# A change to a kernel

A Trainium2 kernel in raw Bass. Each change is traced through the code before it is run; then its result is given, and at the end why.

## The inputs

From the reference program:

~~~python
kernel_name = 'mk_early_fusion_embed_d1_tok_img768_r4_56ce98'
~~~

The reference program's inputs, by name, type and shape:

~~~text
x: float32 [8, 3, 96, 96]
x_txt: int32 [8, 128]
mask_BS_i1_0: int32 [8, 128]
L0_tok_conv_w: float32 [192, 3, 16, 16]
L0_tok_conv_b: float32 [192]
L0_tok_pos_table: float32 [1024, 192]
L0_txt_emb_word: float32 [8000, 192]
L0_txt_emb_pos: float32 [1024, 192]
L0_txt_emb_ln_s: float32 [192]
L0_txt_emb_ln_b: float32 [192]
L0_txt_Wq: float32 [4, 192, 192]
L0_txt_bq: float32 [4, 192]
L0_txt_Wk: float32 [4, 192, 192]
L0_txt_bk: float32 [4, 192]
L0_txt_Wv: float32 [4, 192, 192]
L0_txt_bv: float32 [4, 192]
L0_txt_Wo: float32 [4, 192, 192]
L0_txt_bo: float32 [4, 192]
L0_txt_ln1_s: float32 [4, 192]
L0_txt_ln1_b: float32 [4, 192]
L0_txt_W1: float32 [4, 192, 768]
L0_txt_b1: float32 [4, 768]
L0_txt_W2: float32 [4, 768, 192]
L0_txt_b2: float32 [4, 192]
L0_txt_ln2_s: float32 [4, 192]
L0_txt_ln2_b: float32 [4, 192]
L0_attn_w_q: float32 [192, 192]
L0_attn_w_k: float32 [192, 192]
L0_attn_w_v: float32 [192, 192]
L0_attn_w_o: float32 [192, 192]
L0_attn_b_o: float32 [192]
L0_ffn_in_weight: float32 [768, 192]
L0_ffn_in_bias: float32 [768]
L0_ffn_out_weight: float32 [768, 192]
~~~

## The kernel

This version passes the check below. Parts that the changes do not touch are left out, as marked.

~~~python
from contextlib import ExitStack
import numpy as np
import concourse.bass as bass
from concourse import mybir
F32 = mybir.dt.float32
F32R = mybir.dt.float32r
I32 = mybir.dt.int32
U32 = mybir.dt.uint32
ALU = mybir.AluOpType
ACT = mybir.ActivationFunctionType
AX_X = mybir.AxisListType.X
B, T, D, H, HD, L, FF = 8, 128, 192, 12, 16, 4, 768
# ... lines 13 to 15 left out
NH = N // 2
KT, KD = 2, 96
# ... lines 18 to 23 left out
PAIRS = B // 2
STEPS = L * PAIRS
# ... lines 26 to 35 left out
def program(nc, a_, out):
    ctx = ExitStack()
    with ctx:
        def sb(name, shape, dt=F32):
            return ctx.enter_context(nc.sbuf_tensor(name, shape, dt))
        def sem(name):
            return ctx.enter_context(nc.semaphore(name))
# ... lines 43 to 45 left out
        qkv_dram = [nc.dram_tensor(f"{n}_dram", (B, N * D), F32, kind="Internal").ap() for n in "qkv"]
# ... lines 47 to 51 left out
        wqkv = sb("wqkv", [KD + 1, KT, 2 * QKP + D])
        wo = sb("wo", [KD + 1, KT, D])
        w1 = sb("w1", [KD + 1, KT, FF])
# ... lines 55 to 58 left out
        jwqkv = sb("jwqkv", [KD, KT, 3 * D])
        jwo = sb("jwo", [KD + 1, KT, D])
        jw1 = sb("jw1", [KD + 1, KT, FF])
# ... lines 62 to 77 left out
        hid = sb("hid", [128, STEPS + PAIRS, 2, D])
# ... lines 79 to 86 left out
        hT = sb("hT", [KD + 1, KT, 2 * T])
# ... lines 88 to 100 left out
        aT = sb("aT", [KD + 1, KT, 2 * T])
# ... lines 102 to 107 left out
        h1T = sb("h1T", [KD + 1, KT, 2 * T])
# ... lines 109 to 118 left out
        xn = [sb(f"xn{i}", [NH, 2, D]) for i in range(2)]
        xT = [sb(f"xT{i}", [KD, KT, 2 * NH]) for i in range(2)]
        qkv = [sb(f"qkv{i}", [NH, 2, D]) for i in range(6)]
# ... lines 122 to 124 left out
        jva = sb("jva", [NH, 2, H, VA])
        jq_hi, jqT = (q_[:].rearrange("p g t -> p (g t)")[0:JR * PADH, 0:JG * 2 * NH].rearrange("p (g t) -> p g t", g=JG) for q_ in (q_hi, qT))
        jk_hi, jk_lo = (k_[:].rearrange("p g u r t -> p (g u r t)")[0:JR * PADH, 0:JG * JR * 2 * NH]
                        .rearrange("p (g r t) -> p g r t", g=JG, r=JR) for k_ in (k_hi, k_lo))
        jps = [p_[:].rearrange("p r t -> p (r t)")[0:NH, 0:JR * 2 * NH].rearrange("p (r t) -> p r t", r=JR) for p_ in ps[0:4]]
        jpT = [p_[:].rearrange("p r t -> p (r t)")[0:NH, 0:JR * 2 * NH].rearrange("p (r k t) -> p r k t", r=JR, k=2) for p_ in pT]
        zeros = sb("zeros", [NH, HD])
        jmx = sb("jmx", [NH, JS, JR])
        jrden = sb("jrden", [NH, 2, H])
        jatt = sb("jatt", [NH, 2, D])
        jaT = aT[:, :, 0:2 * NH]
        jz1 = sb("jz1", [NH, 2, D])
        jn1 = sb("jn1", [NH, 2, D])
        jx1T = h1T[:, :, 0:2 * NH]
        jf = f[:, :, 0:2 * NH]
        jout = sb("jout", [NH, 2, D])
        bank = [ctx.enter_context(nc.psum_tensor(f"bank{i}", [128, 512], F32)) for i in range(8)]
# ... lines 142 to 147 stand in the diff
        s_words = sems("s_words_loaded", PAIRS)
        dma_w = {n: sem(f"s_dma_{n}") for n in ("wqkv", "wo", "ln1", "w1", "w2", "ln2")}
        ok_w = {n: sem(f"s_ok_{n}") for n in ("wqkv", "wo", "ln1", "w1", "w2", "ln2")}
        s_ident, s_vset, s_pset = sem("s_ident"), sem("s_vector_constants"), sem("s_pool_constants")
        s_ids_step, s_rows = sem("s_ids_step"), sem("s_rows_ready")
        s_e = sems("s_embedding_step", 5)
        s_img_ps = sems("s_img_psum", 2)
        s_evar, s_erstd = sem("s_evar"), sem("s_erstd")
        s_mask0, s_band, s_mask_ok = sem("s_mask0"), sem("s_band"), sem("s_mask_ready")
        s_img = [sem(f"s_img_ready{i}") for i in range(2)]
        s_img_out, s_img_stored = sem("s_img_out"), sem("s_img_stored")
        s_hid = sem("s_hid_ready")
        s_pair_in, s_hT_ps, s_hT = sem("s_pair_in"), sem("s_hT_psum"), sem("s_hT")
        s_qk_ps, s_kh, s_qk = sem("s_qk_psum"), sem("s_qk_high"), sem("s_qk_split")
        def qk(s, hg):
            return HG * s + hg + 1
        s_v_ps, s_va = sem("s_v_psum"), sem("s_va")
# ... lines 165 to 175 left out
        s_x = sem("s_x_loaded")
        s_xn, s_xT_ps, s_xT = sems("s_xn", 2), sems("s_xT_psum", 2), sems("s_xT", 2)
        s_xst, s_xmv, s_xve, s_xrs = sems("s_xst", 2), sems("s_xmv", 2), sems("s_xve", 2), sems("s_xrs", 2)
        s_qkv_ps, s_qkv_sb = sem("s_qkv_psum"), sem("s_qkv_sbuf")
        def sixth(n, i):
            return 6 * n + i + 1
        s_qkv_stored = sems("s_qkv_stored", 6)
        s_heads = [sem(f"s_{n}_heads_loaded") for n in "qkv"]
        s_stored = sem("s_result_stored")
        j_qdup, j_kdup, j_va = sem("j_q_doubled"), sem("j_k_doubled"), sem("j_values")
        j_qT_ps, j_kT_ps, j_qh, j_qT, j_kh, j_kl = (sem(f"j_{n}") for n in (
# ... lines 187 to 200 left out
        def _(sp):
# ... lines 202 to 212 left out
            before = {"ln2": PAIRS, "w2": 1}
            def load(name, l):
# ... lines 215 to 217 left out
                elif name in ("ln1", "ln2"):
                    src = a_[name][bass.ds(l, 1)].rearrange("o a d -> (o a) d").partition_broadcast(128)
                    sp.dma_start({"ln1": ln1, "ln2": ln2}[name][:], src).then_inc(dma_w[name], 16)
                else:
                    dst = {"wqkv": wqkv, "wo": wo, "w1": w1}[name]
                    sp.dma_start(dst[:], a_[name][bass.ds(l, 1)].rearrange("o p k d -> (o p) k d")).then_inc(dma_w[name], 16)
            for name, _ in weights:
                load(name, 0)
            for name, _ in weights:
                sp.wait_ge(dma_w[name], 32 if name == "w2" else 16)
                sp.sem_inc(ok_w[name], PAIRS)
# ... lines 229 to 237 left out
            with sp.Fori(1, L) as l:
                for name, last_use in weights:
                    sp.wait_ge(last_use, PAIRS * l + before.get(name, 0))
                    load(name, l)
                    sp.wait_ge(dma_w[name], (l + 1) * (32 if name == "w2" else 16))
                    sp.sem_inc(ok_w[name], PAIRS)
            def to_joined(p):
# ... lines 245 to 248 left out
                for b in (2 * p, 2 * p + 1):
                    sp.dma_start(x[:, b], joined[b].rearrange("(p u) d -> p u d", u=2)).then_inc(s_x, 16)
                sp.wait_ge(s_x, 32 * p + 32)
            def store_qkv(p):
                for u in range(2):
                    for j in range(3):
                        sp.wait_ge(s_qkv_sb, sixth(p, 3 * u + j))
                        sp.dma_start(qkv_dram[j][2 * p + u].rearrange("(p c) -> p c", c=2 * D),
                                     qkv[3 * u + j][:].rearrange("p u d -> p (u d)")).then_inc(s_qkv_stored[3 * u + j], 16)
            def load_heads(b):
                for j in range(3):
                    src = qkv_dram[j][bass.ds(b, 1), :].rearrange("o (h p c) -> p (o h) c", h=H, c=2 * HD)
                    sp.dma_start(raw[j].rearrange("p h u d -> p h (u d)"), src).then_inc(s_heads[j], 16)
            to_joined(0)
            to_joined(1)
            store_qkv(0)
            to_joined(2)
            store_qkv(1)
            to_joined(3)
            sp.wait_ge(s_z[1], STEPS + 1)
            for i in range(3):
# ... lines 270 to 284 stand in the diff
                sp.dma_start(out[bass.ds(b - 1, 1)].rearrange("o (p u) d -> p (o u) d", u=2), jout[:]).then_inc(s_stored, 16)
            for b in range(B - 2, B):
                sp.wait_ge(j_out, b + 2)
                sp.dma_start(out[b].rearrange("(p u) d -> p u d", u=2), jout[:]).then_inc(s_stored, 16)
            sp.wait_ge(s_stored, 16 * B)
        @block.gpsimd
        def _(pool):
            g = nc.gpsimd
            pool.wait_ge(s_rows, 1)
            for b in range(B):
                g.indirect_dma_start(words[:, b, :], None, a_["emb_word"],
                                     bass.IndirectOffsetOnAxis(ap=rows[:, b:b + 1].bitcast(U32), axis=0)
                                     ).then_inc(s_words[b // 2], 16)
            g.memset(k_hi[:].bitcast(F32), 0.0)
            g.memset(k_lo[:].bitcast(F32), 0.0)
            g.memset(eps[:, 0, :], EPS_TXT)
            g.memset(eps[:, 1, :], EPS_JOINT)
# ... lines 302 to 309 left out
            for p in range(PAIRS):
# ... lines 311 to 316 left out
            def stage(s):
                pool.wait_ge(s_hid, s + 1)
                if not isinstance(s, int) or s > 0:
# ... lines 320 to 326 left out
            def centre_steps(s, lo, hi):
                for i in range(lo, hi):
# ... lines 329 to 337 left out
            def step(s, first=False, second=False, last=False):
# ... lines 339 to 342 left out
                if not first and not second:
# ... lines 344 to 349 left out
                if not last and (not isinstance(s, int) or s + 2 < STEPS):
                    stage(s + 2)
            stage(0)
            stage(1)
            centre_steps(0, 0, 2)
            step(0, first=True)
            step(1, second=True)
            with pool.Fori(2, STEPS - 1) as s:
                step(s)
            step(STEPS - 1, last=True)
            def x_rstd(p):
                for u in range(2):
                    pool.wait_ge(s_xmv[u], p + 1)
                    g.tensor_tensor(xve[u][:], xmv[u][:, :, 1], eps[0:NH, 1, :], ALU.add).then_inc(s_xve[u], 1)
                    pool.wait_ge(s_xve[u], p + 1)
                    g.tensor_tensor(xrs[u][:], xve[u][:], neg_half[0:NH, 0:2], ALU.pow).then_inc(s_xrs[u], 1)
            x_rstd(0)
            rstd(0, STEPS)
# ... lines 368 to 379 stand in the diff
                    if not first:
                        pool.wait_ge(used, 2 * b)
                    for u in range(2):
                        twice = raw[j][:, :, u, :].unsqueeze(2).to_broadcast([NH, H, 2, HD])
                        i = g.tensor_tensor(pad[:, u], twice, zeros[:].unsqueeze(1).unsqueeze(1).to_broadcast([NH, H, 2, HD]), ALU.add)
                    i.then_inc(done, 1)
            def values(b, first):
                pool.wait_ge(s_heads[2], 16 * b + 16)
                if not first:
                    pool.wait_ge(j_pv, JS * b)
                g.tensor_tensor(jva[:, :, :, 0:HD].rearrange("p u h d -> p h u d"), raw[2],
                                zeros[:].unsqueeze(1).unsqueeze(1).to_broadcast([NH, H, 2, HD]), ALU.add).then_inc(j_va, 1)
            def j_rstd(y):
                pool.wait_ge(j_mv, y + 1)
                g.tensor_tensor(xve[0][:], xmv[0][:, :, 1], eps[0:NH, 1, :], ALU.add).then_inc(j_ve, 1)
                pool.wait_ge(j_ve, y + 1)
# ... lines 396 to 401 stand in the diff
                j_rstd(b - 1)
                doubled(b + 1, False)
                values(b + 1, False)
            j_rstd(B - 2)
            j_rstd(B - 1)
        @block.scalar
        def _(act):
            a = nc.scalar
            def qk_high(s, hg, first):
                act.wait_ge(s_qk_ps, qk(s, hg))
                if not first:
                    act.wait_ge(s_score, group(s - 1, 2 * hg + 1))
                ps_ = M_BANK[QK_AT[hg]]
                a.activation(q_hi[:, hg, :], ps_[:, 0:2 * T], ACT.Copy)
                for r in range(R):
                    rows_ = slice(PADH * r, PADH * r + PADH)
                    i = a.activation(k_hi[rows_, hg, :, r, :], ps_[rows_, 2 * T:4 * T].rearrange("p (u t) -> p u t", u=2), ACT.Copy)
                i.then_inc(s_kh, 1)
            def values(s, first):
# ... lines 421 to 423 left out
                a.activation(va[:, :, :, 0:HD], M_BANK[2][:, 0:2 * D].rearrange("p (u h d) -> p u h d", u=2, h=H), ACT.Copy).then_inc(s_va, 1)
            def transposed_attention(y, first):
# ... lines 426 to 428 left out
                a.activation(aT[0:KD, :, :], M_BANK[1][0:KD, :].rearrange("p (k t) -> p k t", k=KT), ACT.Copy).then_inc(s_aT, 1)
            def gelu(y, c, first=False):
# ... lines 431 to 433 left out
                a.activation(f[:, 2 * c:2 * c + 2, :], M_BANK[UP_AT[c]][:, :].rearrange("p (c t) -> p c t", c=2), ACT.Gelu).then_inc(s_gelu[c], 1)
# ... lines 435 to 437 left out
            def prob_T(s, i, first):
# ... lines 439 to 443 left out
                a.activation(pT[i % 2][:], T_BANK[i % 2][:, :].rearrange("p (r t) -> p r t", r=R), ACT.Copy).then_inc(s_pT, 1)
            def step(s, first, second=False, last=False):
                if not first:
                    transposed_attention(s - 1, second)
# ... lines 448 to 456 left out
                if not first:
                    gelu(s - 1, 0, second)
# ... lines 459 to 464 left out
                    qk_high(s + 1, 1, False)
                prob_T(s, 5, first)
                if not first:
                    gelu(s - 1, 2)
                if not last:
                    prob(s + 1, 0)
                    qk_high(s + 1, 2, False)
                    values(s + 1, False)
            act.wait_ge(s_vset, 1)
            act.wait_ge(s_pset, 1)
            for hg in range(HG):
                qk_high(0, hg, True)
            prob(0, 0)
            values(0, True)
            step(0, True)
            step(1, False, second=True)
            with act.Fori(2, STEPS - 1) as s:
# ... lines 482 to 500 stand in the diff
                    act.wait_ge(j_wo_ps, y)
                a.activation(jaT[0:KD, :, :], M_BANK[2][0:KD, 0:4 * NH].rearrange("p (k t) -> p k t", k=KT), ACT.Copy).then_inc(j_aT, 1)
            def j_q_high(b, first):
                for c in range(2):
                    act.wait_ge(j_qT_ps, half_of(b, c))
                    if c == 0 and not first:
                        act.wait_ge(j_score, nth(b - 1, JS - 1))
                    a.activation(jq_hi[:, 2 * c:2 * c + 2, :], M_BANK[JQ_AT[c]][0:JR * PADH, 0:4 * NH].rearrange("p (g t) -> p g t", g=2),
                                 ACT.Copy).then_inc(j_qh, 1)
            def j_k_high(b, c):
                act.wait_ge(j_kT_ps, half_of(b, c))
                for r in range(JR):
                    rows_ = slice(PADH * r, PADH * r + PADH)
                    i = a.activation(jk_hi[rows_, 2 * c:2 * c + 2, r, :], M_BANK[JK_AT[c]][rows_, 0:4 * NH].rearrange("p (g t) -> p g t", g=2), ACT.Copy)
                i.then_inc(j_kh, 1)
            def j_prob(b, i):
                act.wait_ge(j_centred, nth(b, i))
                a.activation(jps[i % 4], jps[i % 4], ACT.Exp, scale=SCALE).then_inc(j_prob_s, 1)
            def j_prob_T(b, i, first):
                act.wait_ge(j_pT_ps, nth(b, i))
                if i >= 2 or not first:
                    act.wait_ge(j_pv, JS * b + i - 1)
                a.activation(jpT[i % 2], T_BANK[i % 2][0:NH, 0:JR * 2 * NH].rearrange("p (r k t) -> p r k t", r=JR, k=2), ACT.Copy).then_inc(j_pT, 1)
            def j_gelu_of(y, c, first=False):
                act.wait_ge(j_up[c], y + 1)
                if c == 0 and not first:
                    act.wait_ge(j_down, y)
                a.activation(jf[:, 3 * c:3 * c + 3, :], M_BANK[JUP_AT[c]][:, 0:6 * NH].rearrange("p (c t) -> p c t", c=3), ACT.Gelu).then_inc(j_gelu[c], 1)
# ... lines 529 to 548 stand in the diff
                j_prob(b, 7)
                if not last:
                    j_k_high(b + 1, 0)
                j_prob_T(b, 6, first)
                if not last:
                    j_k_high(b + 1, 1)
                j_prob_T(b, 7, first)
                if not last:
                    j_prob(b + 1, 0)
            act.wait_ge(s_pset, 3)
            j_q_high(0, True)
            j_k_high(0, 0)
            j_k_high(0, 1)
            j_prob(0, 0)
            j_step(0, True)
            j_step(1, False, second=True)
            with act.Fori(2, B - 1) as b:
                j_step(b, False)
            j_step(B - 1, False, last=True)
            j_transposed_attention(B - 1, False)
            j_gelu_of(B - 1, 0)
            j_gelu_of(B - 1, 1)
        @block.vector
        def _(dve):
# ... lines 573 to 576 left out
            for t_ in (hT, aT, h1T):
                i = v.memset(t_[KD:KD + 1, :, :], 1.0)
# ... lines 579 to 588 left out
            for p in range(PAIRS):
# ... lines 590 to 613 left out
            for c in range(2):
                dve.wait_ge(s_img_ps[c], 1)
                v.tensor_tensor(img[:, 2 * c:2 * c + 2, :], bank[c][0:IP, 0:2 * D].rearrange("p (c d) -> p c d", c=2),
                                img_pos[:].unsqueeze(1).to_broadcast([IP, 2, D]), ALU.add).then_inc(s_img[c], 1)
            def hT_copy(s, first):
# ... lines 619 to 621 left out
                v.tensor_copy(hT[0:KD, :, :], M_BANK[2][0:KD, :].rearrange("p (k t) -> p k t", k=KT)).then_inc(s_hT, 1)
            def qk_split(s, hg):
                ps_ = M_BANK[QK_AT[hg]]
# ... lines 625 to 676 left out
            def divided_and_shifted(w, y, ln, dst, done):
# ... lines 678 to 680 left out
                for u in range(2):
                    i = v.scalar_tensor_tensor(dst(u), n_[:, u, :], rs[w][:, u:u + 1], ln[:, 1, :], ALU.mult, ALU.add)
                i.then_inc(done, 1)
            def first_sum(y):
                dve.wait_ge(s_wo_ps, y + 1)
                residual_stats(0, y, M_BANK[2], hid[:, bass.ds(y, 1), :, :].rearrange("p o u d -> p (o u) d"))
# ... lines 687 to 692 left out
            def h1T_copy(y, first):
# ... lines 694 to 696 left out
                v.tensor_copy(h1T[0:KD, :, :], M_BANK[1][0:KD, :].rearrange("p (k t) -> p k t", k=KT)).then_inc(s_h1T, 1)
            def second_sum(y):
                dve.wait_ge(s_down, y + 1)
                dve.wait_ge(s_h1b, y + 1)
                residual_stats(1, y, M_BANK[0], h1b[:])
            def second_norm(y):
                centred_and_scaled(1, y, ln2)
                divided_and_shifted(1, y, ln2, lambda u: hid[:, bass.ds(y + PAIRS, 1), u, :].rearrange("p o d -> p (o d)"), s_hid)
            def step(s, first, second=False, last=False):
                mask_and_max(s, 2, first)
                mask_and_max(s, 3, first)
                if not first:
                    first_sum(s - 1)
                    first_norm(s - 1, second)
                mask_and_max(s, 4, first)
                if not first and not second:
                    second_sum(s - 2)
                if not first:
                    h1T_copy(s - 1, second)
# ... lines 716 to 719 left out
                if not first and not second:
# ... lines 721 to 725 left out
                else:
                    for u in range(2):
                        x_stats(u, u, 0)
                normalise(s, first)
                if not last:
                    mask_and_max(s + 1, 1, False)
                    qk_split(s + 1, 2)
            def x_stats(u, b, n):
                for h in range(2):
                    i = v.bn_stats(xst[u][:, h, :], x[:, bass.ds(b, 1), h, :].rearrange("p o d -> p (o d)"))
                i.then_inc(s_xst[u], 1)
                dve.wait_ge(s_xst[u], n + 1)
                v.memset(tick[:], 0.0)
                for h in range(2):
                    i = v.bn_aggr(xmv[u][:, h, :], xst[u][:, h, :])
                i.then_inc(s_xmv[u], 1)
            def x_apply(u, b, n, first):
                dve.wait_ge(s_xmv[u], n + 1)
                dve.wait_ge(s_xrs[u], n + 1)
                if not first:
                    dve.wait_ge(s_xT_ps[u], n)
                for h in range(2):
# ... lines 748 to 766 stand in the diff
            mask_and_max(0, 0, True)
            mask_and_max(0, 1, True)
            step(0, True)
            step(1, False, second=True)
            with dve.Fori(2, STEPS - 1) as s:
                step(s, False)
            dve.wait_ge(s_x, 32)
            step(STEPS - 1, False, last=True)
            for u in range(2):
                x_apply(u, u, 0, True)
            for u in range(2):
                x_T(u, 0, True)
            first_sum(STEPS - 1)
            dve.wait_ge(s_x, 64)
            for u in range(2):
                x_stats(u, 2 + u, 1)
            first_norm(STEPS - 1, False)
            second_sum(STEPS - 2)
            for u in range(2):
                x_apply(u, 2 + u, 1, False)
            h1T_copy(STEPS - 1, False)
# ... lines 788 to 797 stand in the diff
                    v.scalar_tensor_tensor(jqT[:, 2 * c:2 * c + 2, :], jq_hi[:, 2 * c:2 * c + 2, :].bitcast(F32), low_rows[0:JR * PADH, 0:1],
                                           M_BANK[JQ_AT[c]][0:JR * PADH, 0:4 * NH].rearrange("p (g t) -> p g t", g=2), ALU.mult, ALU.add).then_inc(j_qT, 1)
            def j_k_split(b, c):
                dve.wait_ge(j_kh, half_of(b, c))
                for r in range(JR):
                    rows_ = slice(PADH * r, PADH * r + PADH)
                    i = v.tensor_tensor(jk_lo[rows_, 2 * c:2 * c + 2, r, :], M_BANK[JK_AT[c]][rows_, 0:4 * NH].rearrange("p (g t) -> p g t", g=2),
                                        jk_hi[rows_, 2 * c:2 * c + 2, r, :].bitcast(F32), ALU.subtract)
                i.then_inc(j_kl, 1)
            def j_centre(b, i, first):
                dve.wait_ge(j_score, nth(b, i))
                s_ = S_BANK[i % 2][0:NH, 0:JR * 2 * NH].rearrange("p (r t) -> p r t", r=JR)
                v.tensor_reduce(jmx[:, i, :], s_, AX_X, ALU.max).then_inc(j_max, 1)
                dve.wait_ge(j_max, JS * b + i + 1)
                if i >= 4:
                    dve.wait_ge(j_pT_ps, nth(b, i - 4))
                elif not first:
# ... lines 815 to 826 left out
            def j_first_sum(y):
                dve.wait_ge(j_out, y + 1)
                dve.wait_ge(j_wo_ps, y + 1)
                v.tensor_tensor(jz1[:], M_BANK[0][0:NH, 0:2 * D].rearrange("p (h d) -> p h d", h=2),
# ... lines 831 to 840 left out
            def j_norm(y, first):
                dve.wait_ge(j_mv, y + 1)
                dve.wait_ge(j_rs, y + 1)
                if not first:
                    dve.wait_ge(j_x1T_ps, y)
                for h in range(2):
                    i = v.tensor_scalar(jn1[:, h, :], jz1[:, h, :], xmv[0][:, h, 0:1], xrs[0][:, h:h + 1], ALU.subtract, ALU.mult)
                i.then_inc(j_n1, 1)
            def j_x1T_copy(y, first):
                dve.wait_ge(j_x1T_ps, y + 1)
                if not first:
                    dve.wait_ge(j_up[1], y)
                v.tensor_copy(jx1T[0:KD, :, :], M_BANK[2][0:KD, 0:4 * NH].rearrange("p (k t) -> p k t", k=KT)).then_inc(j_x1T, 1)
            def j_second_sum(y, first):
                dve.wait_ge(j_down, y + 1)
                if not first:
                    dve.wait_ge(s_stored, 16 * y)
# ... lines 858 to 871 stand in the diff
                if not last:
                    j_q_split(b + 1)
                    j_k_split(b + 1, 0)
                    j_k_split(b + 1, 1)
                j_normalise(b, first)
                if not last:
                    j_centre(b + 1, 0, False)
                if not first:
                    j_second_sum(b - 1, second)
                if not last:
                    j_centre(b + 1, 1, False)
            j_q_split(0)
            j_k_split(0, 0)
            j_k_split(0, 1)
            j_centre(0, 0, True)
            j_centre(0, 1, True)
            j_step(0, True)
            j_step(1, False, second=True)
            with dve.Fori(2, B - 1) as b:
# ... lines 891 to 894 left out
            j_x1T_copy(B - 1, False)
            j_second_sum(B - 1, False)
        @block.tensor
        def _(pe):
# ... lines 899 to 902 left out
            for c in range(IT):
                o = bank[c // 2][0:IP, (c % 2) * D:(c % 2 + 1) * D]
# ... lines 905 to 910 left out
            def transposed(src, dst, n, done):
                for k in range(KT):
                    for u in range(2):
                        i = t.transpose(dst[0:KD, (2 * k + u) * n:(2 * k + u + 1) * n], src[:, u, k * KD:(k + 1) * KD], ident[0:n, 0:n])
                i.then_inc(done, 1)
            def kdim(k):
                return KD + k
            def project_in(s, y=None):
# ... lines 919 to 921 left out
                transposed(pair_in, M_BANK[2], T, s_hT_ps)
            def project_qk(s, hg, y=None):
# ... lines 924 to 932 left out
                for j in range(2):
                    c = j * QKP + hg * 128
                    for k in range(KT):
                        i = t.matmul(M_BANK[QK_AT[hg]][:, j * 2 * T:(j + 1) * 2 * T], wqkv[0:kdim(k), k, c:c + 128],
                                     hT[0:kdim(k), k, :], start=(k == 0), stop=(k == 1))
                i.then_inc(s_qk_ps, 1)
            def project_v(s, y=None):
                if y is not None:
                    pe.wait_ge(s_gelu[1], y + 1)
                for u in range(2):
                    for k in range(KT):
                        i = t.matmul(M_BANK[2][:, u * D:(u + 1) * D], hT[0:kdim(k), k, u * T:(u + 1) * T],
# ... lines 945 to 974 left out
            def transpose_attention(y):
                pe.wait_ge(s_att, y + 1)
                if isinstance(y, int) and y == 0:
# ... lines 978 to 980 left out
                transposed(att, M_BANK[1], T, s_aT_ps)
            def project_out(y, last=False):
# ... lines 983 to 986 left out
                for u in range(2):
                    for k in range(KT):
                        i = t.matmul(M_BANK[2][:, u * D:(u + 1) * D], aT[0:kdim(k), k, u * T:(u + 1) * T], wo[0:kdim(k), k, :],
                                     start=(k == 0), stop=(k == 1))
                i.then_inc(s_wo_ps, 1)
            def mlp_in(y):
                pe.wait_ge(s_h1, y + 1)
                transposed(h1, M_BANK[1], T, s_h1T_ps)
            def mlp_up(y, c, s=None):
# ... lines 996 to 1003 left out
                for q in range(2):
                    m = 2 * c + q
                    for k in range(KT):
                        i = t.matmul(M_BANK[UP_AT[c]][:, q * 2 * T:(q + 1) * 2 * T], w1[0:kdim(k), k, m * 128:(m + 1) * 128],
                                     h1T[0:kdim(k), k, :], start=(k == 0), stop=(k == 1))
                i.then_inc(s_up[c], 1)
            def mlp_down(y, u):
                if u == 0:
# ... lines 1012 to 1014 left out
                    if isinstance(y, int) and y >= STEPS - 2:
# ... lines 1016 to 1018 left out
                for c in range(FC):
                    i = t.matmul(M_BANK[0][:, u * D:(u + 1) * D], f[:, c, u * T:(u + 1) * T], w2[:, c, :], start=(c == 0), stop=(c == FC - 1))
                if u == 1:
                    i.then_inc(s_down, 1)
            def step(s, first=False, second=False, last=False):
                y = None if first else s - 1
                z = None if first or second else s - 2
# ... lines 1026 to 1060 left out
                    score(s + 1, 0, False)
                transpose_probs(s, 5)
                if y is not None:
                    mlp_up(y, 2, nxt)
                weigh(s, 5, first)
                if not last:
                    score(s + 1, 1, False)
                    project_qk(s + 1, 2, y)
                    project_v(s + 1, y)
            project_in(0)
            for hg in range(HG):
                project_qk(0, hg)
            score(0, 0, True)
            score(0, 1, True)
            project_v(0)
            step(0, first=True)
            step(1, second=True)
# ... lines 1078 to 1099 stand in the diff
            for u in range(2):
                j_transpose(0, u, True)
            transpose_attention(STEPS - 1)
            j_project(0, 0, True)
            project_out(STEPS - 1, last=True)
            for u in range(2):
                mlp_down(STEPS - 2, u)
            j_project(0, 1, True)
            mlp_in(STEPS - 1)
            for u in range(2):
                j_transpose(1, u, False)
            mlp_up(STEPS - 1, 0)
            mlp_up(STEPS - 1, 1)
            j_project(1, 0, False)
            mlp_up(STEPS - 1, 2)
# ... lines 1115 to 1131 stand in the diff
                    split_heads(qpad, c, M_BANK[JQ_AT[c]], j_qT_ps)
            def j_keys(b, y=None):
                pe.wait_ge(j_kdup, b + 1)
                for c in range(2):
                    if c == 1:
                        pe.wait_ge(j_qT, half_of(b, 0))
                    elif y is not None:
                        pe.wait_ge(j_gelu[1], y + 1)
                    split_heads(kpad, c, M_BANK[JK_AT[c]], j_kT_ps)
            def split_heads(pad, c, dst, done):
                for g in range(2):
                    for h in range(2):
                        h0 = JR * (2 * c + g)
                        i = t.transpose(dst[0:JR * PADH, (2 * g + h) * NH:(2 * g + h + 1) * NH],
                                        pad[:, h, h0:h0 + JR].rearrange("p r c d -> p (r c d)"), ident[0:NH, 0:NH])
                i.then_inc(done, 1)
            def j_transpose_attention(y, last=False):
                pe.wait_ge(j_att, y + 1)
                if not last:
                    pe.wait_ge(j_kl, half_of(y + 1, 1))
                transposed(jatt, M_BANK[2], NH, j_aT_ps)
            def j_project_out(y):
                pe.wait_ge(j_aT, y + 1)
                for h in range(2):
                    for k in range(KT):
                        i = t.matmul(M_BANK[0][0:NH, h * D:(h + 1) * D], jaT[0:kdim(k), k, h * NH:(h + 1) * NH], jwo[0:kdim(k), k, :],
                                     start=(k == 0), stop=(k == 1))
                i.then_inc(j_wo_ps, 1)
            def j_mlp_in(y):
                pe.wait_ge(j_n1, y + 1)
                transposed(jn1, M_BANK[2], NH, j_x1T_ps)
            def j_mlp_up(y, c):
                if c == 0:
                    pe.wait_ge(j_x1T, y + 1)
                    pe.wait_ge(j_out, y + 1)
                for q in range(3):
                    m = 3 * c + q
                    for k in range(KT):
                        i = t.matmul(M_BANK[JUP_AT[c]][:, q * 2 * NH:(q + 1) * 2 * NH], jw1[0:kdim(k), k, m * 128:(m + 1) * 128],
                                     jx1T[0:kdim(k), k, :], start=(k == 0), stop=(k == 1))
                i.then_inc(j_up[c], 1)
            def j_mlp_down(y, h, b=None):
# ... lines 1174 to 1178 left out
                for c in range(FC):
                    i = t.matmul(M_BANK[1][0:NH, h * D:(h + 1) * D], jf[:, c, h * NH:(h + 1) * NH], jw2[:, c, :],
# ... lines 1181 to 1183 left out
            def j_scores(b, i, first):
                g, half = i // 2, i % 2
                if i == 0:
                    pe.wait_ge(j_qT, half_of(b, 1))
                    pe.wait_ge(j_kl, half_of(b, 1))
# ... lines 1189 to 1196 left out
            def j_transpose_probs(b, i):
                pe.wait_ge(j_prob_s, nth(b, i))
                for r in range(JR):
                    for k in range(2):
                        m = t.transpose(T_BANK[i % 2][0:NH, (2 * r + k) * NH:(2 * r + k + 1) * NH], jps[i % 4][:, r, k * NH:(k + 1) * NH], ident[0:NH, 0:NH])
                m.then_inc(j_pT_ps, 1)
            def j_weigh(b, i, first):
                g, half = i // 2, i % 2
                if i == 0:
                    pe.wait_ge(j_va, b + 1)
                    if not first:
                        pe.wait_ge(j_att, b)
                pe.wait_ge(j_pT, nth(b, i))
                for r in range(JR):
                    for k in range(2):
                        c = (half * H + JR * g + r) * VA
                        m = t.matmul(O_BANK[0:NH, c:c + VA], jpT[i % 2][:, r, k, :], jva[:, k, JR * g + r, :], start=(k == 0), stop=(k == 1))
                m.then_inc(j_pv, 1)
            def j_step(b, first, last=False):
                y = None if first else b - 1
                if not first:
                    j_transpose_attention(y)
                j_transpose_probs(b, 0)
# ... lines 1220 to 1252 stand in the diff
                    j_mlp_down(y, 0, None if last else b + 1)
                j_weigh(b, 7, first)
                if not last:
                    j_scores(b + 1, 0, False)
                if not first:
                    j_mlp_down(y, 1)
                if not last:
                    j_scores(b + 1, 1, False)
            j_queries(0)
            j_keys(0)
            j_scores(0, 0, True)
            j_scores(0, 1, True)
            j_step(0, True)
            with pe.Fori(1, B - 1) as b:
                j_step(b, False)
            j_step(B - 1, False, last=True)
            j_transpose_attention(B - 1, last=True)
            j_project_out(B - 1)
            j_mlp_in(B - 1)
            for c in range(2):
                j_mlp_up(B - 1, c)
            for h in range(2):
                j_mlp_down(B - 1, h)
def kernel(**inputs):
# ... lines 1277 to 1279 left out
    def tiles(w, bias=None):
        o = np.zeros((KD + 1, KT, w.shape[1]), w.dtype)
        o[0:KD] = w.reshape(KT, KD, -1).transpose(1, 0, 2)
        if bias is not None:
            o[KD, 1] = bias
# ... lines 1285 to 1291 left out
    at = np.searchsorted(np.arange(1 / 32, 1, 1 / 32, dtype=np.float32), np.arange(0, 1 - 1e-6, 1 / side, dtype=np.float32), side="right")
    pos_rows = g["L0_tok_pos_table"][(at[:, None] * 32 + at).reshape(-1)]
    arrays = {
# ... lines 1295 to 1313 left out
        "jwqkv": tiles(np.concatenate([g["L0_attn_w_q"].T, g["L0_attn_w_k"].T, g["L0_attn_w_v"].T], 1))[0:KD],
# ... lines 1315 to 1325 left out
~~~

## The check

Each version is built for the chip and then run in the instruction-level simulator with its race detector on. The run must end, and the outputs must be finite and agree with the reference within bounds. A version can fail by a data race, a semaphore race, a deadlock, NaN or inf, wrong values, a read of memory that it has not written, or a refusal by the build. The simulator fills memory that was never written with NaN and refuses most reads of bytes that still belong to an earlier tile.

## Change 1, to the kernel above

~~~diff
--- before.py
+++ after.py
@@ -142,6 +142,7 @@
         S_BANK, T_BANK, O_BANK, M_BANK = bank[0:2], bank[2:4], bank[4], bank[5:8]
         UP_AT, QK_AT = (0, 2, 1), (1, 0, 0)
         JUP_AT, JQ_AT, JK_AT = (1, 0), (2, 1), (0, 2)
+        JQKV_AT = [M_BANK[i] for i in (2, 0, 1, 2, 0, 1)]
         s_ids, s_embtab, s_mask, s_patches, s_conv, s_const = (sem(f"s_{n}_loaded") for n in (
             "ids", "embtab", "mask", "patches", "conv", "const"))
         s_jw = sem("s_joint_weights_loaded")
@@ -270,15 +271,17 @@
                 sp.wait_ge(s_qkv_stored[i], 16)
             load_heads(0)
             store_qkv(2)
-            store_qkv(3)
-            for i in range(6):
-                sp.wait_ge(s_qkv_stored[i], 16 * PAIRS)
+            for i in range(3, 6):
+                sp.wait_ge(s_qkv_stored[i], 16)
             def next_heads(b):
                 sp.wait_ge(j_qdup, b + 1)
                 sp.wait_ge(j_kdup, b + 1)
                 sp.wait_ge(j_va, b + 1)
                 load_heads(b + 1)
             next_heads(0)
+            store_qkv(3)
+            for i in range(6):
+                sp.wait_ge(s_qkv_stored[i], 16 * PAIRS)
             with sp.Fori(1, B - 1) as b:
                 next_heads(b)
                 sp.wait_ge(j_out, b + 1)
@@ -368,12 +371,11 @@
             x_rstd(1)
             rstd(1, STEPS - 1)
             with_bias(STEPS - 1)
+            x_rstd(2)
             rstd(1, STEPS)
             pool.wait_ge(s_score, group(STEPS - 1, TS - 1))
             g.memset(k_hi[:].bitcast(F32), 0.0)
             g.memset(k_lo[:].bitcast(F32), 0.0).then_inc(s_pset, 1)
-            with pool.Fori(2, PAIRS) as p:
-                x_rstd(p)
             def doubled(b, first):
                 for j, (pad, done, used) in enumerate(((qpad, j_qdup, j_qT_ps), (kpad, j_kdup, j_kT_ps))):
                     pool.wait_ge(s_heads[j], 16 * b + 16)
@@ -396,6 +398,7 @@
                 g.tensor_tensor(xrs[0][:], xve[0][:], neg_half[0:NH, 0:2], ALU.pow).then_inc(j_rs, 1)
             doubled(0, True)
             values(0, True)
+            x_rstd(3)
             doubled(1, False)
             values(1, False)
             with pool.Fori(1, B - 1) as b:
@@ -482,19 +485,18 @@
                 step(s, False)
             step(STEPS - 1, False, last=True)
             transposed_attention(STEPS - 1, False)
-            def qkv_out(p, lo, hi, first=False):
+            def qkv_out(p, lo, hi, first=False, at=tuple(bank[2 + i % 3] for i in range(6))):
                 for i in range(lo, hi):
                     act.wait_ge(s_qkv_ps, sixth(p, i))
                     if not first:
                         act.wait_ge(s_qkv_stored[i], 16 * p)
-                    a.activation(qkv[i][:], bank[2 + i % 3][0:NH, 0:2 * D].rearrange("p (h d) -> p h d", h=2), ACT.Copy).then_inc(s_qkv_sb, 1)
+                    a.activation(qkv[i][:], at[i][0:NH, 0:2 * D].rearrange("p (h d) -> p h d", h=2), ACT.Copy).then_inc(s_qkv_sb, 1)
             qkv_out(0, 0, 6, True)
             qkv_out(1, 0, 3)
             for c in range(3):
                 gelu(STEPS - 1, c)
             qkv_out(1, 3, 6)
-            with act.Fori(2, PAIRS) as p:
-                qkv_out(p, 0, 6)
+            qkv_out(2, 0, 6)
             def j_transposed_attention(y, first):
                 act.wait_ge(j_aT_ps, y + 1)
                 if not first:
@@ -529,20 +531,25 @@
             def j_step(b, first, second=False, last=False):
                 if not first:
                     j_transposed_attention(b - 1, second)
+                j_prob_T(b, 0, first)
                 j_prob(b, 1)
-                j_prob_T(b, 0, first)
+                j_prob_T(b, 1, first)
                 j_prob(b, 2)
-                j_prob_T(b, 1, first)
+                j_prob_T(b, 2, first)
                 j_prob(b, 3)
-                j_prob_T(b, 2, first)
+                j_prob_T(b, 3, first)
                 j_prob(b, 4)
-                j_prob_T(b, 3, first)
+                if first:
+                    qkv_out(3, 0, 3, at=JQKV_AT)
                 j_prob(b, 5)
+                if not first:
+                    j_gelu_of(b - 1, 0, second)
                 j_prob_T(b, 4, first)
+                if first:
+                    qkv_out(3, 3, 6, at=JQKV_AT)
+                if not first:
+                    j_gelu_of(b - 1, 1)
                 j_prob(b, 6)
-                if not first:
-                    j_gelu_of(b - 1, 0, second)
-                    j_gelu_of(b - 1, 1)
                 j_prob_T(b, 5, first)
                 if not last:
                     j_q_high(b + 1, False)
@@ -748,19 +755,11 @@
                     i = v.tensor_scalar(xn[u][:, h, :], x[:, bass.ds(b, 1), h, :].rearrange("p o d -> p (o d)"),
                                         xmv[u][:, h, 0:1], xrs[u][:, h:h + 1], ALU.subtract, ALU.mult)
                 i.then_inc(s_xn[u], 1)
-            def x_T(u, n, first):
+            def x_T(u, n, first, src=None):
                 dve.wait_ge(s_xT_ps[u], n + 1)
                 if not first:
                     dve.wait_ge(s_qkv_ps, sixth(n - 1, 3 * u + 2))
-                v.tensor_copy(xT[u][:], bank[u][0:KD, 0:4 * NH].rearrange("p (k t) -> p k t", k=KT)).then_inc(s_xT[u], 1)
-            def x_pair(n):
-                for u in range(2):
-                    dve.wait_ge(s_x, 32 * n + 32)
-                    x_stats(u, 2 * n + u, n)
-                for u in range(2):
-                    x_apply(u, 2 * n + u, n, False)
-                for u in range(2):
-                    x_T(u, n, False)
+                v.tensor_copy(xT[u][:], (src or bank[u])[0:KD, 0:4 * NH].rearrange("p (k t) -> p k t", k=KT)).then_inc(s_xT[u], 1)
             hT_copy(0, True)
             for hg in range(HG):
                 qk_split(0, hg)
@@ -788,10 +787,15 @@
             second_norm(STEPS - 2)
             for u in range(2):
                 x_T(u, 1, False)
+            dve.wait_ge(s_x, 96)
+            for u in range(2):
+                x_stats(u, 4 + u, 2)
+            for u in range(2):
+                x_apply(u, 4 + u, 2, False)
             second_sum(STEPS - 1)
+            for u in range(2):
+                x_T(u, 2, False)
             second_norm(STEPS - 1)
-            with dve.Fori(2, PAIRS) as n:
-                x_pair(n)
             def j_q_split(b):
                 for c in range(2):
                     dve.wait_ge(j_qh, half_of(b, c))
@@ -858,14 +862,23 @@
                 v.tensor_tensor(jout[:], M_BANK[1][0:NH, 0:2 * D].rearrange("p (h d) -> p h d", h=2), jz1[:], ALU.add).then_inc(j_out, 1)
             def j_step(b, first, second=False, last=False):
                 j_centre(b, 2, first)
+                if first:
+                    dve.wait_ge(s_x, 128)
+                    for u in range(2):
+                        x_stats(u, 6 + u, 3)
                 if not first:
                     j_first_sum(b - 1)
                 j_centre(b, 3, first)
+                if first:
+                    for u in range(2):
+                        x_apply(u, 6 + u, 3, False)
                 if not first:
                     j_norm(b - 1, second)
+                    j_x1T_copy(b - 1, second)
                 j_centre(b, 4, first)
-                if not first:
-                    j_x1T_copy(b - 1, second)
+                if first:
+                    for u in range(2):
+                        x_T(u, 3, False, M_BANK[u])
                 j_centre(b, 5, first)
                 j_centre(b, 6, first)
                 j_centre(b, 7, first)
@@ -1078,22 +1091,26 @@
             with pe.Fori(2, STEPS - 1) as s:
                 step(s)
             step(STEPS - 1, last=True)
-            def j_transpose(n, u, first):
+            def j_transpose(n, u, first, dst=None):
                 pe.wait_ge(s_xn[u], n + 1)
                 if first:
                     pe.wait_ge(s_masked, group(STEPS - 1, TS - 2 + u))
-                transposed(xn[u], bank[u], NH, s_xT_ps[u])
-            def j_project(n, u, first):
+                transposed(xn[u], dst or bank[u], NH, s_xT_ps[u])
+            def j_project(n, u, first, at=bank[2:5]):
                 pe.wait_ge(s_xT[u], n + 1)
                 if first and u == 0:
                     pe.wait_ge(s_pT, group(STEPS - 1, TS - 1))
                     pe.wait_ge(s_att, STEPS)
                 for j in range(3):
+                    if n == PAIRS - 1:
+                        if u == 0:
+                            pe.wait_ge(j_kl, 2)
+                            pe.wait_ge(s_xT[1], n + 1)
                     if not (first and u == 0):
                         pe.wait_ge(s_qkv_sb, 6 * n + 3 * u + j - 2)
                     for h in range(2):
                         for k in range(KT):
-                            i = t.matmul(bank[2 + j][0:NH, h * D:(h + 1) * D], xT[u][:, k, h * NH:(h + 1) * NH],
+                            i = t.matmul(at[j][0:NH, h * D:(h + 1) * D], xT[u][:, k, h * NH:(h + 1) * NH],
                                          jwqkv[:, k, j * D:(j + 1) * D], start=(k == 0), stop=(k == 1))
                     i.then_inc(s_qkv_ps, 1)
             pe.wait_ge(s_jw, 64)
@@ -1115,17 +1132,18 @@
             j_project(1, 1, False)
             for u in range(2):
                 mlp_down(STEPS - 1, u)
-            with pe.Fori(2, PAIRS) as n:
-                for u in range(2):
-                    j_transpose(n, u, False)
-                for u in range(2):
-                    j_project(n, u, False)
-            pe.wait_ge(s_qkv_sb, 6 * PAIRS)
+            for u in range(2):
+                j_transpose(2, u, False)
+            for u in range(2):
+                j_project(2, u, False)
+            pe.wait_ge(s_qkv_sb, 6 * 3)
             pe.wait_ge(s_z[1], STEPS + 1)
-            pe.wait_ge(s_xT[0], PAIRS)
-            pe.wait_ge(s_xT[1], PAIRS)
+            pe.wait_ge(s_xT[0], 3)
+            pe.wait_ge(s_xT[1], 3)
             def j_queries(b, y=None):
                 pe.wait_ge(j_qdup, b + 1)
+                if isinstance(b, int) and b == 1:
+                    pe.wait_ge(s_qkv_sb, 6 * PAIRS)
                 for c in range(2):
                     if c == 1 and y is not None:
                         pe.wait_ge(j_gelu[0], y + 1)
@@ -1220,33 +1238,41 @@
                 j_scores(b, 2, first)
                 if not first:
                     j_project_out(y)
+                j_transpose_probs(b, 1)
                 j_weigh(b, 0, first)
-                j_transpose_probs(b, 1)
                 j_scores(b, 3, first)
+                j_transpose_probs(b, 2)
                 j_weigh(b, 1, first)
-                j_transpose_probs(b, 2)
                 j_scores(b, 4, first)
+                if first:
+                    pe.wait_ge(j_kl, 2)
+                    for u in range(2):
+                        j_transpose(PAIRS - 1, u, False, M_BANK[u])
                 if not first:
                     j_mlp_in(y)
+                j_transpose_probs(b, 3)
                 j_weigh(b, 2, first)
-                j_transpose_probs(b, 3)
+                if first:
+                    j_project(PAIRS - 1, 0, False, JQKV_AT[0:3])
+                if not first:
+                    j_mlp_up(y, 0)
                 j_scores(b, 5, first)
-                if not first:
-                    j_mlp_up(y, 0)
+                j_transpose_probs(b, 4)
                 j_weigh(b, 3, first)
-                j_transpose_probs(b, 4)
+                if first:
+                    j_project(PAIRS - 1, 1, False, JQKV_AT[3:6])
+                if not first:
+                    j_mlp_up(y, 1)
                 j_scores(b, 6, first)
-                if not first:
-                    j_mlp_up(y, 1)
+                j_transpose_probs(b, 5)
                 j_weigh(b, 4, first)
-                j_transpose_probs(b, 5)
                 j_scores(b, 7, first)
                 if not last:
                     j_queries(b + 1, y)
                 j_weigh(b, 5, first)
+                j_transpose_probs(b, 6)
                 if not last:
                     j_keys(b + 1, y)
-                j_transpose_probs(b, 6)
                 j_weigh(b, 6, first)
                 j_transpose_probs(b, 7)
                 if not first:
~~~

### Trace

1. Hunks in order.
- `JQKV_AT`: names M2, M0, M1, M2, M0, M1, that is banks 7, 5, 6 twice.
- sp: waits `s_qkv_stored[3..5]` at 16, issues `next_heads(0)`, then `store_qkv(3)` and the full store wait.
- Pool: `x_rstd(2)` goes before `rstd(1, STEPS)`, `x_rstd(3)` goes between `values(0)` and `doubled(1)`, and the loop goes away.
- ACT: `qkv_out` takes `at`; pair 2 is unrolled; pair 3 moves into `j_step(0)`; `j_prob_T(i)` precedes `j_prob(i+1)` for the early i; the two gelus are spread out.
- DVE: `x_T` takes `src`; pair 2 is woven around `second_sum(15)`; pair 3 sits in `j_step(0)`; `j_x1T_copy` precedes centre 4.
- PE: `j_transpose` and `j_project` take a destination; pair 3 sits in `j_step(0)` on banks 5 to 7; thresholds drop to 18 and 3; `j_queries(1)` waits for 24; `j_transpose_probs` moves ahead of `j_weigh`.

2. Can the sp wait at 16 on `s_qkv_stored[3..5]` be met by the wrong store? Stores of pairs 1 and 2 use the same semaphores. ACT writes `qkv[i]` for pair p only after `act.wait_ge(s_qkv_stored[i], 16 * p)`, and sp issues that store only after `s_qkv_sb` reaches `sixth(p, i)`. Store 1 of slot i therefore starts after store 0 gave its full 16. This matches the Trainium skill's DMA rule that only the full increment means landed data. `load_heads(1)` reads row 1 of `qkv_dram`, which pair 0 with u=1 wrote, while `store_qkv(3)` writes rows 6 and 7. Batches 2 and up load only after the wait for 64. The ordering is closed.

3. Pair 2 on the front path. DVE runs `second_norm(14)`, `x_T(u,1)`, waits `s_x` 96, then `x_stats` and `x_apply` for n=2, `second_sum(15)`, `x_T(u,2)`, `second_norm(15)`. `s_x` 96 needs `to_joined(2)`, which sp reaches after `store_qkv(0)`. That needs only ACT's six copies of pair 0. The opening lines of `to_joined` are left out; producing pair 2 ends with `second_norm(14)`, already behind DVE at this point. `x_apply` needs `s_xrs[u]` at 3 from Pool's `x_rstd(2)`. Pool reaches it after `rstd(1, 15)` and `with_bias(15)`, neither of which needs `second_sum(15)`. The later `rstd(1, STEPS)` does need that sum, so the old Pool order would not serve; the diff moves the call in front of it.

4. PE for pair 2. `mlp_down(15)` comes before `j_transpose(2, u)`, so `second_sum(15)` can finish before `x_T(u,2)` waits for `s_xT_ps[u]` at 3. Writing banks 0 and 1 again is covered by `j_project(1,u)` having waited for `s_xT[u]` at 2. `j_project(2,0)` with j=0 waits for `s_qkv_sb` 10, the copy of pair 1, i=3, out of bank 2. ACT's pair 2 needs `s_qkv_stored` 32, from `store_qkv(1)`, whose copies precede it on ACT. No cycle.

5. Do the lowered waits before `j_queries(0)` still protect the banks? Attention uses S in banks 0 and 1, T in 2 and 3, O in 4. `s_xT` at 3 shows that `x_T(2)` left banks 0 and 1; `s_qkv_sb` at 18 shows that pair 2 left 2 to 4. `s_z[1]` is still waited. Pair 3 never touches banks 0 to 4, so 18 and 3 are the right counts.

6. Pair 3 in M banks, PE side. M2 holds query half 0 and key half 1, M1 query half 1, M0 key half 0. Before `j_transpose(3,u)` into M0 and M1, PE waits `j_kl` at 2. DVE's query splits precede the key splits, and each split waited for ACT's read through `j_qh` or `j_kh`, so all readers are done. `j_project(3,0)` waits `s_xT[0]` at 4 and `s_xT[1]` at 4 before writing M2, M0, M1; hence neither transpose is still being read when M0 and M1 are overwritten. For u=1 the waits are 19, 20, 21: the copies i=0, 1, 2 out of those same banks. ACT reads by `at=JQKV_AT` with the full index i, matching 0:3 and 3:6.

7. Could `j_queries(1)` overwrite banks still being copied? `isinstance(b, int) and b == 1` holds when called as b+1 from `j_step(0)`, and PE waits 24. `j_keys(1)` comes later on PE. The loop calls, for batches 2 and up, come after that wait.

8. Deadlock in `j_step(0)`, run by hand.
- DVE: centre 2, stats of pair 3, centre 3, apply, centre 4, `x_T`, centre 5.
- PE: tp0, scores 2, tp1, weigh 0, scores 3, tp2, weigh 1, scores 4, transposes, tp3, weigh 2, project u=0, scores 5, tp4, weigh 3, project u=1, scores 6.
- ACT: T0, p1, T1, p2, T2, p3, T3, p4, copies 0 to 2, p5, T4, copies 3 to 5, p6.

Centre 4 needs scores 4, ahead of the transposes. The transposes need `s_xn` 4, from apply, ahead of centre 4. p4 needs centre 4, ahead of `x_T`. Copies 0 to 2 need project u=0; project u=1 needs those copies; p5 needs centre 5, whose scores 5 precedes project u=1. T4 needs tp4, also earlier. p6 needs scores 6, after project u=1, while copies 3 to 5 need only that project. The chain resolves.

9. Pool and sp beside it. `x_rstd(3)` waits `s_xmv[u]` at 4 after `values(0)`; DVE's stats need nothing from `doubled(1)`. `doubled(1)` needs `load_heads(1)`, which sp issues before it blocks in `store_qkv(3)`. Had sp stored first, it would only have been later. ACT's copies of pair 3 need `s_qkv_stored[i]` 48, from `store_qkv(2)`, issued before `next_heads(0)`.

10. Reuse of `xmv`, `xrs`, `xn`, `xT`. `x_apply(...,2)` waited for Pool's `xrs` before `x_stats` of n=3 rewrote `xmv`. `xn[u]` is rewritten after `s_xT_ps[u]` 3, `xT[u]` after `s_qkv_ps` 15 or 18. `j_first_sum(0)` uses `xmv[0]` in `j_step(1)`, after `x_apply(3)` on the same queue. The aliases behind `raw`, `qpad` and `x` are left out; earlier, though, `load_heads(0)` and `doubled(0)` could already overlap the pair 3 application.

11. The transpose/weigh swap. tp(i) overwrites T_BANK[i%2], read by `j_prob_T(i-2)`. It now precedes weigh(i-1) but follows weigh(i-2), which waited `j_pT` for i-2. For tp(b,1) the predecessor is weigh(b-1,7). On ACT, `j_prob_T(b,2)` waits `j_pv` at JS*b+1, given by weigh 0, placed after tp1; tp1 needs p1, which ACT issues after T0. Consistent for b=0, a middle b and b=7.

12. Steady batches. `j_x1T_copy(y)` ahead of centre 4 needs `j_mlp_in`, placed after scores 4; that needs `j_n1`, produced right after centre 3. `j_mlp_up(y,0)` into M1 waits `j_x1T` and `j_out`. ACT's gelu 0 follows p5, while up 0 precedes scores 5; gelu 1 follows T4, while up 1 follows tp4 and weigh 3, which needs T3 only. Up 1 into M0 follows `j_first_sum`, through `j_x1T`. tp6 ahead of `j_keys` needs p6, issued before the query copies. Nothing closes a circle.

13. Operands: ACT and DVE read fp32 PSUM at column 0 and PE writes at most 384 columns of one bank, all legal. No buffer is added. The riskiest new access is pair 3's projection into M2, M0, M1 amid attention; `pe.wait_ge(s_xT[1], n + 1)`, `j_kl` 2 and the running `s_qkv_sb` waits close it, with 24 at `j_queries(1)`. The forecast is a pass, with residual doubt over hidden lines.

Verdict before the run: it passes the check (chance of passing: 86 in 100).

### Result

The version passed the check.

## Why change 1 passed

A near version deadlocked:

~~~text
DeadlockException: Deadlock detected!
simulate(): machine quiescent with 42 timeline(s) still parked — deadlock:
  core 0 I-1952: parked on SemWait { wait: SyncWait { sync_type: semaphore, id: 227, ant_name: Some("j_score"), wait_mode: sem_ge_imm, wait_value: Some(6), wait_reg: None }, receive_overhead_ns: 7 }
  core 0 I-238: parked on SemWait { wait: SyncWait { sync_type: semaphore, id: 207, ant_name: Some("s_qkv_sbuf"), wait_mode: sem_ge_imm, wait_value: Some(19), wait_reg: None }, receive_overhead_ns: 0 }
[cut]
~~~

From that version to this one:

~~~diff
--- before.py
+++ after.py
@@ -537,11 +537,9 @@
                 j_prob(b, 2)
                 j_prob_T(b, 2, first)
-                if first:
-                    qkv_out(3, 0, 2, at=JQKV_AT)
                 j_prob(b, 3)
                 j_prob_T(b, 3, first)
+                j_prob(b, 4)
                 if first:
-                    qkv_out(3, 2, 4, at=JQKV_AT)
-                j_prob(b, 4)
+                    qkv_out(3, 0, 3, at=JQKV_AT)
                 j_prob(b, 5)
                 if not first:
@@ -549,5 +547,5 @@
                 j_prob_T(b, 4, first)
                 if first:
-                    qkv_out(3, 4, 6, at=JQKV_AT)
+                    qkv_out(3, 3, 6, at=JQKV_AT)
                 if not first:
                     j_gelu_of(b - 1, 1)
~~~

The place most likely to break is `j_step(0)`, where ACT copies pair 3 out while PE depends on ACT's exponentials. PE runs `j_transpose_probs(b, 3)`, `j_weigh(b, 2, first)`, then `j_project(PAIRS - 1, 0, ...)`; that transpose waits for `j_prob(b, 3)`. ACT must therefore issue `j_prob(b, 3)` before copy 0 and, by the same rule one stage later, `j_prob(b, 4)` before copy 3. This version does both: p3, T3, p4, `qkv_out(3, 0, 3, at=JQKV_AT)`, p5, T4, `qkv_out(3, 3, 6, ...)`.

The near version put `qkv_out(3, 0, 2, ...)` ahead of `j_prob(b, 3)`. Copy 0 waited on `s_qkv_ps` for the projection, the projection sat behind transpose 3, and transpose 3 waited for p3 behind copy 0. The message fits. `s_qkv_sbuf` never reaches 19, the first copy of pair 3; the parked waiter is likely sp in `store_qkv(3)`. `j_score` 6 is likely `j_centre(0, 5)`, since `j_scores(b, 5, first)` follows the projection on PE. PE's and ACT's own waits are cut. A second cycle lay behind it: `qkv_out(3, 2, 4, ...)` before p4, with copy 3 needing the u=1 projection after transpose 4 (not run that far). The rule comes from the code: waits on in-order queues must not form a cycle.

On a chip. No chip run of this version is shown, and a pass in the simulator leaves that open.

The trace in hindsight. The forecast was right. Step 8 decided it: its order lists are correct, and it ties copies 0 to 2 to project u=0 and notes that project u=1 needs those copies. It left the deciding edge, p3 before transpose 3 before project u=0, to the printed order.

Step 11 is false in "It now precedes weigh(i-1)": `j_transpose_probs` 6 follows `j_weigh(b, 5, first)` and 7 follows `j_weigh(b, 6, first)`; the claim holds only for 1 to 5. The reuse argument survives. The other recounted values (10, 19 to 21, 24, 48, 64) agree.

Step 3 rested on the unprinted `rstd` body and the unprinted opening of `to_joined`, step 10 on unprinted aliases. The result settles those only for the simulator.

To carry over. When work of one phase is woven into another phase's queues, follow, for each inserted wait, the producer's predecessors on its own engine, and check that none needs an instruction queued behind that wait.
